# A change to a kernel

A Trainium2 kernel in raw Bass. Each change is traced through the code before it is run; then its result is given, and at the end why.

## The reference

~~~python
import numpy as np
import jax
import jax.numpy as jnp
def _softmax(x, axis=-1):
    return jax.nn.softmax(x, axis=axis)
def _gelu(x):
    return jax.nn.gelu(x, approximate=True)
def _silu(x):
    return jax.nn.silu(x)
def _sigmoid(x):
    return jax.nn.sigmoid(x)
def _layernorm(x, axis=-1, eps=1e-05):
    m = jnp.mean(x, axis=axis, keepdims=True)
    v = jnp.var(x, axis=axis, keepdims=True)
    return (x - m) / jnp.sqrt(v + eps)
def _scatter_add(tgt, idx, src, axis=0):
    return tgt.at[idx].add(src)
def _segment_sum(src, seg, n):
    return jax.ops.segment_sum(src, seg, n)
kernel_name = 'mk_gnn_preln_d1_gnn_r8_e85c33'
def setup_inputs(seed: int=0):
    np.random.seed(seed)
    _w = jnp.asarray
    def _rec_inputs():
        import jax
        import jax.numpy as jnp
        _gk = jax.random.key(seed)
        x = -6.415e-05 + 1 * jax.random.normal(jax.random.fold_in(_gk, 1), (1250, 1024), jnp.float32)
        src = jax.random.randint(jax.random.fold_in(_gk, 2), (20000,), 0, 1250, jnp.int32)
        dst = jax.random.randint(jax.random.fold_in(_gk, 3), (20000,), 0, 1250, jnp.int32)
        _o = jnp.argsort(dst, stable=True)
        src = src[_o]
        dst = dst[_o]
        edge_type_8 = jax.random.randint(jax.random.fold_in(_gk, 12), (20000,), 0, 8, jnp.int32)
        return (x, src, dst, edge_type_8)
    x, src, dst, edge_type_8 = _rec_inputs()
    def _L0_gnn_setup():
        import jax, jax.numpy as jnp
        import numpy as np
        N, D, R, E = (1250, 1024, 8, 10000)
        def _rgcn(x, edge_index, edge_type, weight, root, bias):
            src, dst = (edge_index[0], edge_index[1])
            msgs = x[src]
            out = x @ root + bias
            n = x.shape[0]
            for r in range(weight.shape[0]):
                mask = (edge_type == r).astype(x.dtype)
                sums = jax.ops.segment_sum(msgs * mask[:, None], dst, num_segments=n)
                cnt = jax.ops.segment_sum(mask, dst, num_segments=n)
                mean = sums / jnp.maximum(cnt, 1.0)[:, None]
                out = out + mean @ weight[r]
            return out
        key = jax.random.key(seed)
        ks = jax.random.split(key, 8)
        s = 1.0 / np.sqrt(D)
        x = jax.random.normal(ks[0], (N, D), dtype=jnp.float32)
        edge_index = jax.random.randint(ks[1], (2, E), 0, N, dtype=jnp.int64)
        edge_type = jax.random.randint(ks[2], (E,), 0, R, dtype=jnp.int64)
        weight = jax.random.normal(ks[3], (R, D, D), dtype=jnp.float32) * s
        root = jax.random.normal(ks[4], (D, D), dtype=jnp.float32) * s
        bias = jnp.zeros((D,), dtype=jnp.float32)
        w_gate = jax.random.normal(ks[5], (2 * D, D), dtype=jnp.float32) * (1.0 / np.sqrt(2 * D))
        b_gate = jnp.zeros((D,), dtype=jnp.float32)
        return {'x': x, 'edge_index': edge_index, 'edge_type': edge_type, 'weight': weight, 'root': root, 'bias': bias, 'w_gate': w_gate, 'b_gate': b_gate}
    _L0_gnn_all = _L0_gnn_setup()
    _L0_gnn_in = {k: v for k, v in _L0_gnn_all.items() if k in ('weight', 'root', 'bias', 'w_gate', 'b_gate')}
    del _L0_gnn_all
    return {'x': x, 'src': src, 'dst': dst, 'edge_type_8': edge_type_8, 'L0_gnn_weight': _L0_gnn_in['weight'], 'L0_gnn_root': _L0_gnn_in['root'], 'L0_gnn_bias': _L0_gnn_in['bias'], 'L0_gnn_w_gate': _L0_gnn_in['w_gate'], 'L0_gnn_b_gate': _L0_gnn_in['b_gate']}
def reference(x, src, dst, edge_type_8, L0_gnn_weight, L0_gnn_root, L0_gnn_bias, L0_gnn_w_gate, L0_gnn_b_gate):
    import jax
    import jax.numpy as jnp
    def _L0_gnn_ref(x, edge_index, edge_type, weight, root, bias, w_gate, b_gate):
        import jax, jax.numpy as jnp
        import numpy as np
        N, D, R, E = (1250, 1024, 8, 10000)
        def _rgcn(x, edge_index, edge_type, weight, root, bias):
            src, dst = (edge_index[0], edge_index[1])
            msgs = x[src]
            out = x @ root + bias
            n = x.shape[0]
            for r in range(weight.shape[0]):
                mask = (edge_type == r).astype(x.dtype)
                sums = jax.ops.segment_sum(msgs * mask[:, None], dst, num_segments=n)
                cnt = jax.ops.segment_sum(mask, dst, num_segments=n)
                mean = sums / jnp.maximum(cnt, 1.0)[:, None]
                out = out + mean @ weight[r]
            return out
        u = _rgcn(x, edge_index, edge_type, weight, root, bias)
        z = jnp.concatenate([u, x], axis=1) @ w_gate + b_gate
        h = jnp.tanh(u) * z + x * (1.0 - z)
        return h
    edge_index = jnp.stack([src, dst])
    h = jnp.maximum(_layernorm(x, axis=-1), 0.0)
    x = x + _L0_gnn_ref(h, edge_index, edge_type_8, L0_gnn_weight, L0_gnn_root, L0_gnn_bias, L0_gnn_w_gate, L0_gnn_b_gate)
    return x
_drawn_inputs = setup_inputs
def setup_inputs(seed=0):
    import zlib
    import numpy as np
    out = dict(_drawn_inputs(seed))
    spreads = {'L0_gnn_bias': (0.0, 0.1), 'L0_gnn_b_gate': (0.0, 0.1)}
    factors = {}
    for name, (base, spread) in spreads.items():
        noise = np.random.default_rng([zlib.crc32(name.encode()), seed]).standard_normal(out[name].shape)
        drawn = base * np.exp(spread * noise) if base else spread * noise
        out[name] = jnp.asarray(drawn.astype(out[name].dtype))
    for name, factor in factors.items():
        out[name] = (out[name] * factor).astype(out[name].dtype)
    return out
~~~

## The kernel

This version passes the check below. Parts that the changes do not touch are left out, as marked.

~~~python
from contextlib import ExitStack
import concourse.bass as bass
from concourse import mybir
F32 = mybir.dt.float32
F16 = mybir.dt.float16
BF16 = mybir.dt.bfloat16
I32 = mybir.dt.int32
U16 = mybir.dt.uint16
ALU = mybir.AluOpType
ACT = mybir.ActivationFunctionType
AX = mybir.AxisListType
P = 128
ROUND = 1.5 * 2.0 ** 23
H_SCALE = 1024.0
def gated_rgcn_preln(nc, x, src, dst, edge_type, weight, root, bias, w_gate, b_gate, out):
    N, D = x.shape
    R = weight.shape[0]
    E = src.shape[0]
    KT = D // P
    EP = 125
    EC = E // EP
    DT = 125
    NJ = N // DT
    NG = R * NJ
    TMAX = 320
    assert EP * EC == E and NJ * DT == N and 2 * NG + E // P + 1 + 4 <= TMAX + 2
    RING = 4
    LT = [(i * P, min(P, N - i * P)) for i in range((N + P - 1) // P)]
    NB = [(0, 4), (4, 4), (8, 2)]
    NCOL = [(a * DT, c * DT) for a, c in NB]
    NU = len(NB) * KT
    FB = [(0, 512), (512, 512), (1024, N - 1024)]
    GC = 3
    GCH = [(g, min(GC, NG - g)) for g in range(0, NG, GC)]
    HC = 512
    GW = KT * DT
    NBANK = 3
    BANK0 = 5
    STEPS = [3, 2, 2, 3, 2, 2, 3, 2, 3, 2]
    assert len(STEPS) == NJ and sum(STEPS) == NU and KT == 8 and NJ % 2 == 0
    PEEKS = (2, R - 2, 0)
    assert EC % (4 * KT) == 0
    STAGE = 4
    h_rows = nc.dram_tensor("h_rows", [N, 2 * D], F16).ap()
    mean_t = nc.dram_tensor("mean_t", [NG, P, 2 * GW], F16).ap()
    h_t = nc.dram_tensor("h_t", [P, KT, N], F32).ap()
    zh_t = nc.dram_tensor("zh_t", [KT, P, N], F32).ap()
    ctx = ExitStack()
    with ctx:
        def sb(name, shape, dt):
            return ctx.enter_context(nc.sbuf_tensor(name, shape, dt))
        def sem(name):
            return ctx.enter_context(nc.semaphore(name))
        A = sb("A", [P, KT * N], F32)
        uT = sb("uT", [P, KT, N], F32)
        W = sb("W", [P, 2, KT * D], F32)
        G = sb("G", [P, RING, 2 * D], F16)
        F = sb("F", [P, KT * N], F32)
        ident = sb("ident", [P, P], F32)
        ones_bf = sb("ones_bf", [P, P], BF16)
        before = sb("before", [P, P], BF16)
        upper = sb("upper", [NG, NG + 1], BF16)
        ones_h = sb("ones_h", [P, 2], F16)
        iota_t = sb("iota_t", [P, TMAX], F16)
        iota_d = sb("iota_d", [P, DT], F16)
        edge_src = sb("edge_src", [P, TMAX], I32)
        edge_dst = sb("edge_dst", [P, TMAX], F32)
        idx = sb("idx", [P, RING, 1], I32)
        dcol = sb("dcol", [P, RING, 1], F32)
        onehot = sb("onehot", [P, RING, P], F16)
        bounds = sb("bounds", [P, NG + 2], I32)
        bias_t = sb("bias_t", [P, KT], F32)
        bgate_t = sb("bgate_t", [P, KT], F32)
        stats = sb("stats", [P, 2, 2, 6], F32)
        mv = sb("mv", [P, 2, 2], F32)
        sd = sb("sd", [P, 2, 4], F32)
        inv = sb("inv", [P, 2, 2], F32)
# ... lines 78 to 83 left out
        SCAN = NG * EC
        scan = F[:, 0:SCAN // 2].bitcast(BF16)
        scan_u = F[:, 0:SCAN // 2].bitcast(U16)
        at = SCAN // 2
        hilo = F[:, at:at + 2 * D].bitcast(F16).rearrange("p (b n) -> p b n", b=2)
        at += 2 * D
        lo_hot = F[:, at:at + 4 * P // 2].bitcast(F16).rearrange("p (b n) -> p b n", b=4)
        at += 4 * P // 2
        hi_val = F[:, at:at + 4 * TMAX].bitcast(F16).rearrange("p (b v n) -> p b v n", b=4, v=2)
        assert at + 4 * TMAX <= KT * N
        hot = W[:, 1, 0:SCAN // 2].bitcast(BF16)
        ints = sb("ints", [P, 3, EC], I32)
        src_i, dst_i, typ_i = (ints[0:EP, b, :] for b in range(3))
        ework = G[:, 2:4, :].bitcast(F32).rearrange("p b n -> p (b n)")
        src_f, dst_f, typ_f, grp, dst1, key, pos, hi_t, = (ework[0:EP, b * EC:(b + 1) * EC] for b in range(8))
        lo_t = typ_f
        natn = F[:, 0:D]
        at = D
        accT = F[:, at:at + 2 * GW].bitcast(F16).rearrange("p (b v n) -> p b v n", b=2, v=2)
        at += 2 * GW
        stage = F[:, at:at + STAGE * D].rearrange("p (b n) -> p b n", b=STAGE)
        at += STAGE * D
        zbuf = F[:, at:at + 2 * HC].rearrange("p (b n) -> p b n", b=2)
        assert at + 2 * HC <= KT * N
        gT = A[:, 0:KT * HC].rearrange("p (k n) -> p k n", k=KT)
        at = KT * HC
        xres = A[:, at:at + 2 * D].rearrange("p (b n) -> p b n", b=2)
        at += 2 * D
        obuf = A[:, at:at + 2 * D].rearrange("p (b n) -> p b n", b=2)
        hz = F[:, 0:4 * HC].rearrange("p (b v n) -> p b v n", b=2, v=2)
# ... lines 114 to 120 left out
        iota_g = sb("iota_g", [P, NG], F32)
        tstart = sb("tstart", [P, NG], F32)
        ntile = sb("ntile", [NG, 4], F32)
        ltile = sb("ltile", [NG, P], BF16)
        ps = ctx.enter_context(nc.psum_tensor("ps", [P, 8, 512], F32))
        s = {n: sem(n) for n in (
            "consts", "consts0", "edges_loaded", "x_loaded0", "x_loaded1", "bias_loaded", "root_loaded", "wh_loaded",
            "var_ready", "sd_ready", "scale_ready", "h_ready", "hi_ready", "hilo_ready", "rows_stored0",
            "rows_stored1", "lnT_done", "hT_ready", "hT_stored", "u_done", "root_evac", "dve_step", "scan_ready",
            "totals_done", "ltile_ready", "bounds_done", "rank_done", "rank_used", "step_ready", "step_used",
            "table_done", "table_ready", "peek_loaded0", "peek_loaded1", "peeked", "wmax_ready", "wall_ready",
            "wscale_ready", "wcol_ready", "idx_ready", "gathered0", "gathered1", "gathered2", "gathered3", "tile_ready", "tile_done",
            "inv_step", "natn_ready", "meanT_done", "mean_hi", "mean_lo", "mean_stored0", "mean_stored1",
            "mean_loaded0", "mean_loaded1", "mean_loaded2", "w_staged0", "w_staged1", "w_staged2", "w_staged3",
            "w_hi", "w_lo", "zh_evac", "zh_stored0", "zh_stored1", "main_done", "u_added", "wu_loaded",
            "hz_loaded0", "hz_loaded1", "z_done", "tanh_ready", "diff_ready", "zsum_ready", "prod_ready", "gate_ready",
            "gateT_done", "res_ready", "xres_loaded0", "xres_loaded1", "out_stored0", "out_stored1", "ring_clear")}
        block = ctx.enter_context(nc.Block())
        def products(r, q):
            n, m = divmod(q, KT)
            a, c = NB[n]
            return r * (KT * NJ) + (KT * (NJ + a) + (m + 1) * c)
        def store_out(sp, i):
            n0, rows = LT[i]
            sp.wait_ge(s["res_ready"], i + 1)
            sp.dma_start(out[n0:n0 + rows, :], obuf[0:rows, i % 2, :]).then_inc(s[f"out_stored{i % 2}"], 16)
        def copy_hT(act, i):
            n0, rows = LT[i]
            act.wait_ge(s["lnT_done"], i + 1)
            b = 2 * (i % 2)
            nc.scalar.activation(hT[:, :, n0:n0 + rows],
                                 ps[:, b:b + 2, :].rearrange("p b (k n) -> p (b k) n", n=P)[:, :, 0:rows],
                                 ACT.Copy).then_inc(s["hT_ready"], 1)
        def root_bank(n, m):
            return (m, 2 + m % 2, 2 + m % 6)[n]
        @block.sync
        def _(sp):
# ... lines 158 to 160 left out
            def load_x(i):
                n0, rows = LT[i]
                sp.dma_start(xbuf[0:rows, i % 2, :], x[n0:n0 + rows, :]).then_inc(s[f"x_loaded{i % 2}"], 16)
            load_x(0)
            load_x(1)
            sp.dma_start(bias_t[:, :], bias.rearrange("(k p) -> p k", p=P), allow_slow_non_contiguous=True).then_inc(s["bias_loaded"], 16)
            sp.dma_start(bgate_t[:, :], b_gate.rearrange("(k p) -> p k", p=P), allow_slow_non_contiguous=True).then_inc(s["bias_loaded"], 16)
            sp.dma_start(W[:, 0, :].rearrange("p (k n) -> p k n", k=KT),
                         root.rearrange("(k p) n -> p k n", p=P)).then_inc(s["root_loaded"], 16)
            for i, (n0, rows) in enumerate(LT):
# ... lines 171 to 174 left out
                sp.dma_start(h_rows[n0:n0 + rows, :], hilo[0:rows, i % 2, :]).then_inc(s[f"rows_stored{i % 2}"], 16)
            sp.wait_ge(s["hT_ready"], len(LT))
            sp.dma_start(h_t, hT).then_inc(s["hT_stored"], 16)
            def load_peek(i, b):
                sp.dma_start(wpeek[:, b, :], wrows[bass.ds(i, 1)].rearrange("a p n -> p (a n)")).then_inc(
                    s[f"peek_loaded{b}"], 16)
            wrows = weight.rearrange("r (k p) n -> (r k) p n", p=P)
            load_peek(0, 0)
            load_peek(1, 1)
            with sp.Fori(1, R * KT // 2) as i:
                for b in range(2):
                    sp.wait_ge(s["peeked"], i * 2 + (b - 1))
                    load_peek(i * 2 + b, b)
            sp.wait_ge(s["rank_used"], len(GCH))
            sp.dma_start(W[:, 1, :].rearrange("p (k n) -> p k n", k=KT),
                         w_gate[D:2 * D, :].rearrange("(k p) n -> p k n", p=P)).then_inc(s["wh_loaded"], 16)
            def store_mean(g, b):
                sp.wait_ge(s["mean_hi"], g + 1)
                sp.wait_ge(s["mean_lo"], g + 1)
                sp.dma_start(mean_t[bass.ds(g, 1)].rearrange("a p n -> p (a n)"),
                             accT[:, b, :, :].rearrange("p v n -> p (v n)")).then_inc(s[f"mean_stored{b}"], 16)
            def load_mean(r, n, stored):
                a, c = NB[n]
                for b in range(2):
                    sp.wait_ge(s[f"mean_stored{b}"], stored)
                sp.dma_start(mean16[:, a:a + c, :, :].rearrange("p j v n -> p j (v n)"),
                             mean_t[bass.ds(r * NJ + a, c)].rearrange("j p n -> p j n")).then_inc(s[f"mean_loaded{n}"], 16)
            for g in range(NJ):
                store_mean(g, g % 2)
            sp.wait_ge(s["main_done"], products(-1, NU - 1))
            sp.wait_ge(s["hT_stored"], 16)
            for n in range(len(NB)):
# ... lines 207 to 214 left out
            sp.dma_start(W[:, 0, :].rearrange("p (k n) -> p k n", k=KT),
                         w_gate[0:D, :].rearrange("(k p) n -> p k n", p=P)).then_inc(s["wu_loaded"], 16)
            sp.wait_ge(s["main_done"], products(R - 1, NU - 1))
            for b in range(2):
                sp.wait_ge(s[f"zh_stored{b}"], 16 * NU // 2)
            for n, (c0, cols) in enumerate(FB):
                for m in range(KT):
# ... lines 222 to 237 left out
        def _(pool):
# ... lines 239 to 262 left out
            for b in range(2):
                pool.wait_ge(s[f"rows_stored{b}"], 16 * (len(LT) // 2))
            turns = pool.value_load(bounds[0:1, NG + 1:NG + 2], min_val=2 * NG // RING, max_val=TMAX // RING)
            last_row = pool.alloc_register("last_row")
            pool.reg_mov(last_row, N - 1)
            def gather(t, b):
                pool.tensor_copy(dcol[:, b, :], edge_dst[:, bass.ds(t, 1)]).then_inc(s["idx_ready"], 1)
                pool.tensor_copy(idx[:, b, :], edge_src[:, bass.ds(t, 1)]).then_inc(s["idx_ready"], 1)
                pool.wait_ge(s["idx_ready"], t * 2 + 2)
                pool.reg_alu(last_row, last_row, N - 1, ALU.min)
                pool.indirect_dma_start(out=G[:, b, :], out_offset=None, in_=h_rows,
                                        in_offset=bass.IndirectOffsetOnAxis(ap=idx[:, b, :], axis=0),
                                        bounds_check=last_row, oob_is_err=False).then_inc(s[f"gathered{b}"], 16)
            def make_onehot(b):
                pool.tensor_scalar(onehot[:, b, 0:DT], iota_d[:, :], dcol[:, b, :], None,
                                   ALU.is_equal).then_inc(s["tile_ready"], 1)
# ... lines 279 to 297 left out
        def _(act):
# ... lines 299 to 316 left out
            act.wait_ge(s["bias_loaded"], 32)
            act.wait_ge(s["hilo_ready"], len(LT))
            def peek(i):
                act.wait_ge(s[f"peek_loaded{i % 2}"], 16 * (i // 2 + 1))
                nc.scalar.activation(wpeek[:, i % 2, :], wpeek[:, i % 2, :], ACT.Abs,
                                     accum_out=wsum[:, i // KT, i % KT:i % KT + 1]).then_inc(s["peeked"], 1)
# ... lines 323 to 331 left out
            def stage_weights(r, k):
                act.dma_start(stage[:, k % STAGE, :],
                              wrows[bass.ds(r * KT + k, 1)].rearrange("a p n -> p (a n)")).then_inc(
                                  s[f"w_staged{k % STAGE}"], 16)
            def copy_scale(r, par):
                nc.scalar.activation(wcol[:, par:par + 1], wscale[:, 0, bass.ds(r, 1)].bitcast(F32),
                                     ACT.Copy).then_inc(s["wcol_ready"], 1)
            def high_weights(r, par, k):
                act.wait_ge(s[f"w_staged{k % STAGE}"], r * (16 * KT // STAGE) + 16 * (k // STAGE + 1))
                if k == 0:
                    act.wait_ge(s["wcol_ready"], r + 1)
                nc.scalar.activation(W16[par][:, 0, k * D:(k + 1) * D], stage[:, k % STAGE, :], ACT.Copy,
                                     scale=wcol[:, par:par + 1]).then_inc(s["w_hi"], 1)
            def high_mean(g, b):
                act.wait_ge(s["meanT_done"], g + 1)
                nc.scalar.activation(accT[:, b, 0, :].rearrange("p (b n) -> p b n", b=2),
                                     ps[:, 3:5, 0:GW // 2], ACT.Copy).then_inc(s["mean_hi"], 1)
            def prepare(r, par, j, first):
                if j < KT:
                    high_weights(r, par, j)
                if j + 1 < KT - STAGE + 1:
                    act.wait_ge(s["w_lo"], r * KT + (j + 1))
                    stage_weights(r, j + STAGE)
                if not (first and j < 2):
                    act.wait_ge(s[f"mean_stored{j % 2}"], r * (16 * NJ // 2) + 16 * (j // 2))
                high_mean(r * NJ + j, j % 2)
            act.wait_ge(s["table_ready"], 1)
            act.wait_ge(s["wscale_ready"], 1)
            for k in range(STAGE):
# ... lines 361 to 376 left out
            def relation_ahead(r, par):
                act.wait_ge(s["w_lo"], r * KT)
                for k in range(STAGE):
                    stage_weights(r, k)
                copy_scale(r, par)
                for j in range(NJ):
                    prepare(r, par, j, False)
            act.wait_ge(s["main_done"], products(-1, NU - 1))
            relation_ahead(1, 1)
            with act.Fori(1, R // 2) as rp:
                for par in range(2):
                    act.wait_ge(s["main_done"], products(rp * 2 + (par - 2), NU - 1))
                    relation_ahead(rp * 2 + par, par)
            act.wait_ge(s["u_added"], R * NU)
            for q in range(len(FB) * KT):
                n, m = divmod(q, KT)
# ... lines 393 to 398 left out
        def _(dve):
            steps = [0]
            def step(ins):
                steps[0] += 1
                ins.then_inc(s["dve_step"], 1)
                dve.wait_ge(s["dve_step"], steps[0])
            def split_low(i):
                rows = LT[i][1]
                dve.wait_ge(s["hi_ready"], i + 1)
                nc.vector.scalar_tensor_tensor(out=hilo[0:rows, i % 2, D:2 * D], in0=hbuf[0:rows, i % 2, :],
                                               scalar=H_SCALE, in1=hilo[0:rows, i % 2, 0:D], op0=ALU.mult,
                                               op1=ALU.subtract).then_inc(s["hilo_ready"], 1)
            for i, (n0, rows) in enumerate(LT):
# ... lines 412 to 422 left out
                nc.vector.scalar_tensor_tensor(out=sd[0:rows, b, 2:3], in0=mv[0:rows, b, 0:1], scalar=-1.0,
                                               in1=sd[0:rows, b, 1:2], op0=ALU.mult,
                                               op1=ALU.mult).then_inc(s["scale_ready"], 1)
                if i >= 1:
                    split_low(i - 1)
            split_low(len(LT) - 1)
            dve.wait_ge(s["lnT_done"], len(LT))
            dve.wait_ge(s["hilo_ready"], len(LT))
            dve.wait_ge(s["edges_loaded"], 48)
            dve.wait_ge(s["consts"], 6)
# ... lines 433 to 448 left out
            nc.vector.tensor_tensor_scan(out=scan[0:EP, :], data0=scan[0:EP, :], data1=hot[0:EP, :], initial=0.0,
                                         op0=ALU.mult, op1=ALU.add).then_inc(s["scan_ready"], 1)
            dve.wait_ge(s["totals_done"], 1)
            step(nc.vector.tensor_scalar(ntile[:, 0:1], ps[0:NG, 0, 0:1], (P - 1) / 2, 1.0 / P, ALU.add, ALU.mult))
            step(nc.vector.tensor_scalar(ntile[:, 1:2], ntile[:, 0:1], ROUND, None, ALU.add))
            step(nc.vector.tensor_scalar(ntile[:, 2:3], ntile[:, 1:2], -ROUND, 2.0, ALU.add, ALU.max))
            nc.vector.tensor_scalar(ltile[:, :], ones_bf[0:NG, :], ntile[:, 2:3], None,
                                    ALU.mult).then_inc(s["ltile_ready"], 1)
            dve.wait_ge(s["bounds_done"], 1)
            nc.vector.tensor_copy(bounds[:, 0:NG], ps[:, 1, 0:NG])
# ... lines 459 to 465 left out
            for ch, (g0, gn) in enumerate(GCH):
                dve.wait_ge(s["rank_done"], ch + 1)
                for g in range(g0, g0 + gn):
                    last = nc.vector.scalar_tensor_tensor(
                        out=pos3[:, g, :], in0=ps[0:EP, 2 + ch % 6, (g - g0) * EC:(g - g0 + 1) * EC],
                        scalar=tstart[0:EP, g:g + 1], in1=hot3[:, g, :], op0=ALU.add, op1=ALU.mult)
                last.then_inc(s["rank_used"], 1)
            dve.wait_ge(s["rank_used"], len(GCH))
            step(nc.vector.tensor_reduce(pos, pos3.rearrange("p g c -> p c g"), AX.X, ALU.add))
            step(nc.vector.tensor_scalar(hi_t, pos, -(P - 1) / 2, 1.0 / P, ALU.add, ALU.mult))
# ... lines 476 to 478 left out
            def table_step(c, b):
                nc.vector.tensor_scalar(lo_hot[0:EP, b, :], iota_t[0:EP, 0:P], lo_t[:, bass.ds(c, 1)], None, ALU.is_equal)
                nc.vector.tensor_scalar(hi_val[0:EP, b, 0, :], iota_t[0:EP, :], hi_t[:, bass.ds(c, 1)],
                                        src_f[:, bass.ds(c, 1)], ALU.is_equal, ALU.mult)
                nc.vector.tensor_scalar(hi_val[0:EP, b, 1, :], iota_t[0:EP, :], hi_t[:, bass.ds(c, 1)],
                                        dst1[:, bass.ds(c, 1)], ALU.is_equal, ALU.mult).then_inc(s["step_ready"], 1)
            for b in range(4):
                table_step(b, b)
# ... lines 487 to 494 left out
            dve.wait_ge(s["table_ready"], 1)
            dve.wait_ge(s["peeked"], R * KT)
            nc.vector.tensor_reduce(wmax[:, 0, :], wsum[:, :, :], AX.X, ALU.max).then_inc(s["wmax_ready"], 1)
            dve.wait_ge(s["wall_ready"], 1)
            step(nc.vector.tensor_scalar(wexp[:, 0, :], wmax[:, 1, :].bitcast(I32), 23, None, ALU.logical_shift_right))
            step(nc.vector.tensor_scalar(wexp[:, 1, :], wexp[:, 0, :], -1.0, 2.0 * 127 + 14, ALU.mult, ALU.add))
            step(nc.vector.tensor_scalar(wexp[:, 2, :], wexp[:, 1, :], 254.0, 1.0, ALU.min, ALU.max))
            step(nc.vector.tensor_scalar(wexp[:, 3, :], wexp[:, 2, :], -1.0, 254.0 - 10, ALU.mult, ALU.add))
            step(nc.vector.tensor_scalar(wexp[:, 3, :], wexp[:, 3, :], 0.0, None, ALU.max))
            nc.vector.tensor_scalar(wscale[:, 0, :], wexp[:, 2, :], 23, None, ALU.arith_shift_left)
            nc.vector.tensor_scalar(wscale[:, 1, :], wexp[:, 3, :], 23, None, ALU.arith_shift_left).then_inc(s["wscale_ready"], 1)
            dve.wait_ge(s["wscale_ready"], 1)
            def mean_rows(g, first):
                end = dve.value_load(bounds[0:1, bass.ds(g + 1, 1)], min_val=2, max_val=TMAX - RING)
                dve.wait_ge(s["tile_done"], end)
                nc.vector.tensor_scalar(inv[0:DT, 0, 0:1], ps[0:DT, 2, 0:1], 1.0, None, ALU.max).then_inc(s["inv_step"], 1)
                dve.wait_ge(s["inv_step"], g * 2 + 1)
                nc.vector.reciprocal(inv[0:DT, 0, 1:2], inv[0:DT, 0, 0:1]).then_inc(s["inv_step"], 1)
                dve.wait_ge(s["inv_step"], g * 2 + 2)
                if not first:
                    dve.wait_ge(s["meanT_done"], g)
                nc.vector.tensor_scalar(natn[0:DT, :], ps[0:DT, 0:2, :].rearrange("p b n -> p (b n)"),
                                        inv[0:DT, 0, 1:2], None, ALU.mult).then_inc(s["natn_ready"], 1)
            def low_mean(g, b):
                dve.wait_ge(s["mean_hi"], g + 1)
                nc.vector.tensor_tensor(accT[:, b, 1, :].rearrange("p (b n) -> p b n", b=2), ps[:, 3:5, 0:GW // 2],
                                        accT[:, b, 0, :].rearrange("p (b n) -> p b n", b=2),
                                        ALU.subtract).then_inc(s["mean_lo"], 1)
            def low_weights(r, par, k):
                dve.wait_ge(s["w_hi"], r * KT + (k + 1))
                nc.vector.scalar_tensor_tensor(out=W16[par][:, 1, k * D:(k + 1) * D], in0=stage[:, k % STAGE, :],
                                               scalar=wscale[:, 0, bass.ds(r, 1)].bitcast(F32),
                                               in1=W16[par][:, 0, k * D:(k + 1) * D], op0=ALU.mult,
                                               op1=ALU.subtract).then_inc(s["w_lo"], 1)
            def add_bank(r, q):
                n, m = divmod(q, KT)
                c0, cols = NCOL[n]
                u = uT[:, m, c0:c0 + cols]
                dve.wait_ge(s["main_done"], products(r, q))
                nc.vector.scalar_tensor_tensor(out=u, in0=ps[:, BANK0 + q % NBANK, 0:cols],
                                               scalar=wscale[:, 1, bass.ds(r, 1)].bitcast(F32), in1=u, op0=ALU.mult,
                                               op1=ALU.add).then_inc(s["u_added"], 1)
            for j in range(NJ):
                if j < KT:
                    low_weights(0, 0, j)
                mean_rows(j, j == 0)
                low_mean(j, j % 2)
            def relation(r, par):
                q = 0
                for j in range(NJ):
                    if j < KT:
                        low_weights(r + 1, par, j)
                    mean_rows(r * NJ + (NJ + j), False)
                    for _ in range(STEPS[j]):
                        add_bank(r, q)
                        q += 1
                    low_mean(r * NJ + (NJ + j), j % 2)
            dve.wait_ge(s["root_evac"], NU)
            with dve.Fori(0, R // 2 - 1) as rp:
                relation(rp * 2, 1)
                relation(rp * 2 + 1, 0)
            relation(R - 2, 1)
            for q in range(NU):
                add_bank(R - 1, q)
            dve.wait_ge(s["u_added"], R * NU)
            for n, (c0, cols) in enumerate(FB):
                for m in range(KT):
# ... lines 562 to 574 left out
                    nc.vector.tensor_tensor(diff[:, q % 2, 0:cols], diff[:, q % 2, 0:cols], hz[:, q % 2, 1, 0:cols],
                                            ALU.mult).then_inc(s["prod_ready"], 1)
                    dve.wait_ge(s["prod_ready"], q + 1)
                    if n and m == 0:
# ... lines 579 to 590 left out
        def _(pe):
            pe.wait_ge(s["consts"], 6)
            for i, (n0, rows) in enumerate(LT):
# ... lines 594 to 596 left out
                for k in range(KT):
                    last = nc.tensor.transpose(ps[:, 2 * (i % 2) + k // 4, (k % 4) * P:(k % 4) * P + rows],
                                               hbuf[0:rows, i % 2, k * P:(k + 1) * P], ident[0:rows, 0:rows])
                last.then_inc(s["lnT_done"], 1)
            def root_product(n, m, k, bank):
                c0, cols = NCOL[n]
                out_bank = ps[:, bank, 0:cols]
                last = nc.tensor.matmul(out_bank, W[:, 0, k * D + m * P:k * D + (m + 1) * P], hT[:, k, c0:c0 + cols],
                                        start=(k == 0), stop=(k == KT - 1), skip_group_check=True)
                if k == KT - 1:
                    last.then_inc(s["u_done"], 1)
            def root_block(n):
                for m in range(KT):
                    if n == 2 and m >= 6:
                        pe.wait_ge(s["root_evac"], 2 * KT + m - 5)
                    for k in range(KT):
                        root_product(n, m, k, root_bank(n, m))
            pe.wait_ge(s["root_loaded"], 16)
            pe.wait_ge(s["hT_ready"], len(LT))
            root_block(0)
            pe.wait_ge(s["root_evac"], KT)
# ... lines 618 to 620 left out
            nc.tensor.matmul(ps[0:NG, 0, 0:1], scan3[:, :, EC - 1], ones_bf[0:EP, 0:1], start=True,
                             stop=True).then_inc(s["totals_done"], 1)
            pe.wait_ge(s["ltile_ready"], 1)
            nc.tensor.matmul(ps[:, 1, 0:NG + 1], ltile[:, :], upper[:, :], start=True, stop=True).then_inc(s["bounds_done"], 1)
            for ch, (g0, gn) in enumerate(GCH):
                if ch >= 6:
# ... lines 627 to 629 left out
                nc.tensor.matmul(o, before[0:EP, 0:EP], hot[0:EP, g0 * EC:(g0 + gn) * EC], start=False,
                                 stop=True).then_inc(s["rank_done"], 1)
            pe.wait_ge(s["rank_used"], len(GCH))
            def table_step(c, b, first):
                pe.wait_ge(s["step_ready"], c + 1)
                for v in range(2):
                    last = nc.tensor.matmul(ps[:, v, 0:TMAX], lo_hot[0:EP, b, :], hi_val[0:EP, b, v, :], start=first,
                                            stop=True, skip_group_check=True)
                last.then_inc(s["step_used"], 1)
            SPM = EC // KT
            for m in range(KT):
# ... lines 641 to 647 left out
            pe.wait_ge(s["root_evac"], 2 * KT)
            pe.wait_ge(s["step_used"], EC)
            nc.tensor.matmul(ps[:, 2, 0:2], lo_hot[0:EP, 0, :], hi_val[0:EP, 0, 0, 0:2], start=True,
                             stop=True).then_inc(s["table_done"], 1)
            root_block(2)
            pe.wait_ge(s["root_evac"], NU)
            pe.wait_ge(s["table_ready"], 1)
            def sum_tile(t, first):
                pe.wait_ge(s["tile_ready"], t + 1)
                slot = t % RING
                rows = G[:, :, :].rearrange("p b n -> p (b n)")
                hot_t = onehot[:, :, :].rearrange("p b n -> p (b n)")[:, bass.ds(slot * P, DT)]
                for half in range(2):
                    for part in range(2):
                        nc.tensor.matmul(ps[0:DT, half, :], hot_t,
                                         rows[:, bass.ds(slot * (2 * D) + (part * D + half * HC), HC)],
                                         start=first and part == 0, stop=True, skip_group_check=True)
                nc.tensor.matmul(ps[0:DT, 2, 0:2], hot_t, ones_h[:, :], start=first, stop=True,
                                 skip_group_check=True).then_inc(s["tile_done"], 1)
            def sum_group(g, first):
                t0 = pe.value_load(bounds[0:1, bass.ds(g, 1)], min_val=0, max_val=TMAX - RING)
                t1 = pe.value_load(bounds[0:1, bass.ds(g + 1, 1)], min_val=2, max_val=TMAX - RING)
                if not first:
                    pe.wait_ge(s["natn_ready"], g)
                sum_tile(t0, True)
                with pe.Fori(t0 + 1, t1) as t:
                    sum_tile(t, False)
            def turn_group(g, first):
                pe.wait_ge(s["natn_ready"], g + 1)
                if not first:
                    pe.wait_ge(s["mean_lo"], g)
                for k in range(KT):
                    last = nc.tensor.transpose(ps[:, 3 + k // 4, (k % 4) * DT:(k % 4 + 1) * DT],
                                               natn[0:DT, k * P:(k + 1) * P], ident[0:DT, 0:DT])
                last.then_inc(s["meanT_done"], 1)
            pe.wait_ge(s["wh_loaded"], 16)
            pe.wait_ge(s["wscale_ready"], 1)
            q = 0
            for j in range(NJ):
                sum_group(j, j == 0)
                for i in range(STEPS[j]):
                    if i == 1:
                        turn_group(j, j == 0)
                    n, m = divmod(q, KT)
                    c0, cols = NCOL[n]
                    if q >= NBANK:
                        pe.wait_ge(s["zh_evac"], q - NBANK + 1)
                    for k in range(KT):
                        last = nc.tensor.matmul(ps[:, BANK0 + q % NBANK, 0:cols], W[:, 1, k * D + m * P:k * D + (m + 1) * P],
                                                hT[:, k, c0:c0 + cols], start=(k == 0), stop=(k == KT - 1))
                    last.then_inc(s["main_done"], NB[n][1])
                    q += 1
            pe.wait_ge(s["zh_evac"], NU)
            def product_bank(r, par, q, first):
                n, m = divmod(q, KT)
                a, c = NB[n]
                if m == 0:
                    pe.wait_ge(s[f"mean_loaded{n}"], r * 16 + 16)
                if not first:
                    pe.wait_ge(s["u_added"], r * NU + (q - NBANK + 1))
                o = ps[:, BANK0 + q % NBANK, 0:c * DT].rearrange("p (j d) -> p j d", j=c)
                for k in range(KT):
                    for w_part, h_part in ((0, 0), (0, 1), (1, 0)):
                        last = nc.tensor.matmul(o, W16[par][:, w_part, k * D + m * P:k * D + (m + 1) * P],
                                                mean16[:, a:a + c, h_part, k * DT:(k + 1) * DT],
                                                start=(k == 0 and w_part + h_part == 0),
                                                stop=(k == KT - 1 and w_part == 1))
                last.then_inc(s["main_done"], c)
            def relation(r, par, first):
                pe.wait_ge(s["w_lo"], r * KT + KT)
                q = 0
                for j in range(NJ):
                    sum_group(r * NJ + (NJ + j), False)
                    for i in range(STEPS[j]):
                        if i == 1:
                            turn_group(r * NJ + (NJ + j), False)
                        product_bank(r, par, q, first and q < NBANK)
                        q += 1
            relation(0, 0, True)
            relation(1, 1, False)
            with pe.Fori(1, R // 2 - 1) as rp:
                relation(rp * 2, 0, False)
                relation(rp * 2 + 1, 1, False)
            relation(R - 2, 0, False)
            pe.wait_ge(s["w_lo"], R * KT)
            for q in range(NU):
                product_bank(R - 1, 1, q, False)
            pe.wait_ge(s["u_added"], R * NU)
            pe.wait_ge(s["wu_loaded"], 16)
            for n, (c0, cols) in enumerate(FB):
                for m in range(KT):
# ... lines 739 to 741 left out
                    for k in range(KT):
                        last = nc.tensor.matmul(ps[:, m % 4, 0:cols], W[:, 0, k * D + m * P:k * D + (m + 1) * P],
                                                uT[:, k, c0:c0 + cols], start=(k == 0), stop=(k == KT - 1))
                    last.then_inc(s["z_done"], 1)
                pe.wait_ge(s["gate_ready"], (n + 1) * KT)
                for i in range(c0 // P, (c0 + cols + P - 1) // P):
# ... lines 748 to 750 left out
                    for k in range(KT):
                        last = nc.tensor.transpose(ps[0:rows, 4 + 2 * (i % 2) + k // 4, (k % 4) * P:(k % 4 + 1) * P],
                                                   gT[:, k, i * P - c0:i * P - c0 + rows], ident[:, :])
                    last.then_inc(s["gateT_done"], 1)
_INS = ['x', 'src', 'dst', 'edge_type_8', 'L0_gnn_weight', 'L0_gnn_root', 'L0_gnn_bias', 'L0_gnn_w_gate', 'L0_gnn_b_gate']
def kernel(**inputs):
# ... lines 757 to 762 left out
    for name in _INS:
        a = _np.ascontiguousarray(inputs[name])
        arrays[f"in_{name}_dram"] = a
        args.append(nc.dram_tensor(f"in_{name}_dram", a.shape, _mybir.dt.from_np(a.dtype), kind="ExternalInput").ap())
    shape = tuple(inputs['x'].shape)
    out = nc.dram_tensor("out_dram", shape, _mybir.dt.float32, kind="ExternalOutput").ap()
# ... lines 769 to 772 left out
~~~

## The check

Each version is built for the chip and then run in the instruction-level simulator with its race detector on. The run must end, and the outputs must be finite and agree with the reference within bounds. A version can fail by a data race, a semaphore race, a deadlock, NaN or inf, wrong values, a read of memory that it has not written, or a refusal by the build. The simulator fills memory that was never written with NaN and refuses most reads of bytes that still belong to an earlier tile.

## Change 1, to the kernel above

~~~diff
--- before.py
+++ after.py
@@ -34,10 +34,10 @@
     GCH = [(g, min(GC, NG - g)) for g in range(0, NG, GC)]
     HC = 512
     GW = KT * DT
-    NBANK = 3
-    BANK0 = 5
+    NBANK = 4
+    BANK0 = 4
     STEPS = [3, 2, 2, 3, 2, 2, 3, 2, 3, 2]
-    assert len(STEPS) == NJ and sum(STEPS) == NU and KT == 8 and NJ % 2 == 0
+    assert len(STEPS) == NJ and sum(STEPS) == NU and NU % NBANK == 0 and KT == 8 and NJ % 2 == 0
     PEEKS = (2, R - 2, 0)
     assert EC % (4 * KT) == 0
     STAGE = 4
@@ -60,7 +60,7 @@
         ones_bf = sb("ones_bf", [P, P], BF16)
         before = sb("before", [P, P], BF16)
         upper = sb("upper", [NG, NG + 1], BF16)
-        ones_h = sb("ones_h", [P, 2], F16)
+        ones_h = sb("ones_h", [P, P], F16)
         iota_t = sb("iota_t", [P, TMAX], F16)
         iota_d = sb("iota_d", [P, DT], F16)
         edge_src = sb("edge_src", [P, TMAX], I32)
@@ -97,8 +97,9 @@
         ework = G[:, 2:4, :].bitcast(F32).rearrange("p b n -> p (b n)")
         src_f, dst_f, typ_f, grp, dst1, key, pos, hi_t, = (ework[0:EP, b * EC:(b + 1) * EC] for b in range(8))
         lo_t = typ_f
-        natn = F[:, 0:D]
-        at = D
+        meanT = F[:, 0:GW]
+        inv_count = F[:, GW:GW + DT]
+        at = GW + DT
         accT = F[:, at:at + 2 * GW].bitcast(F16).rearrange("p (b v n) -> p b v n", b=2, v=2)
         at += 2 * GW
         stage = F[:, at:at + STAGE * D].rearrange("p (b n) -> p b n", b=STAGE)
@@ -130,7 +131,7 @@
             "totals_done", "ltile_ready", "bounds_done", "rank_done", "rank_used", "step_ready", "step_used",
             "table_done", "table_ready", "peek_loaded0", "peek_loaded1", "peeked", "wmax_ready", "wall_ready",
             "wscale_ready", "wcol_ready", "idx_ready", "gathered0", "gathered1", "gathered2", "gathered3", "tile_ready", "tile_done",
-            "inv_step", "natn_ready", "meanT_done", "mean_hi", "mean_lo", "mean_stored0", "mean_stored1",
+            "inv_step", "meanT_ready", "mean_hi", "mean_lo", "mean_stored0", "mean_stored1",
             "mean_loaded0", "mean_loaded1", "mean_loaded2", "w_staged0", "w_staged1", "w_staged2", "w_staged3",
             "w_hi", "w_lo", "zh_evac", "zh_stored0", "zh_stored1", "main_done", "u_added", "wu_loaded",
             "hz_loaded0", "hz_loaded1", "z_done", "tanh_ready", "diff_ready", "zsum_ready", "prod_ready", "gate_ready",
@@ -343,9 +344,8 @@
                 nc.scalar.activation(W16[par][:, 0, k * D:(k + 1) * D], stage[:, k % STAGE, :], ACT.Copy,
                                      scale=wcol[:, par:par + 1]).then_inc(s["w_hi"], 1)
             def high_mean(g, b):
-                act.wait_ge(s["meanT_done"], g + 1)
-                nc.scalar.activation(accT[:, b, 0, :].rearrange("p (b n) -> p b n", b=2),
-                                     ps[:, 3:5, 0:GW // 2], ACT.Copy).then_inc(s["mean_hi"], 1)
+                act.wait_ge(s["meanT_ready"], g + 1)
+                nc.scalar.activation(accT[:, b, 0, :], meanT, ACT.Copy).then_inc(s["mean_hi"], 1)
             def prepare(r, par, j, first):
                 if j < KT:
                     high_weights(r, par, j)
@@ -504,21 +504,21 @@
             nc.vector.tensor_scalar(wscale[:, 0, :], wexp[:, 2, :], 23, None, ALU.arith_shift_left)
             nc.vector.tensor_scalar(wscale[:, 1, :], wexp[:, 3, :], 23, None, ALU.arith_shift_left).then_inc(s["wscale_ready"], 1)
             dve.wait_ge(s["wscale_ready"], 1)
-            def mean_rows(g, first):
+            def mean_rows(g):
                 end = dve.value_load(bounds[0:1, bass.ds(g + 1, 1)], min_val=2, max_val=TMAX - RING)
                 dve.wait_ge(s["tile_done"], end)
-                nc.vector.tensor_scalar(inv[0:DT, 0, 0:1], ps[0:DT, 2, 0:1], 1.0, None, ALU.max).then_inc(s["inv_step"], 1)
+                nc.vector.tensor_scalar(inv_count, ps[:, 2, 0:DT], 1.0, None,
+                                        ALU.max).then_inc(s["inv_step"], 1)
                 dve.wait_ge(s["inv_step"], g * 2 + 1)
-                nc.vector.reciprocal(inv[0:DT, 0, 1:2], inv[0:DT, 0, 0:1]).then_inc(s["inv_step"], 1)
+                nc.vector.reciprocal(inv_count, inv_count).then_inc(s["inv_step"], 1)
                 dve.wait_ge(s["inv_step"], g * 2 + 2)
-                if not first:
-                    dve.wait_ge(s["meanT_done"], g)
-                nc.vector.tensor_scalar(natn[0:DT, :], ps[0:DT, 0:2, :].rearrange("p b n -> p (b n)"),
-                                        inv[0:DT, 0, 1:2], None, ALU.mult).then_inc(s["natn_ready"], 1)
+                nc.vector.tensor_tensor(meanT.rearrange("p (a k n) -> p a k n", a=2, n=DT),
+                                        ps[:, 0:2, 0:GW // 2].rearrange("p a (k n) -> p a k n", n=DT),
+                                        inv_count.unsqueeze(1).unsqueeze(1).to_broadcast([P, 2, KT // 2, DT]),
+                                        ALU.mult).then_inc(s["meanT_ready"], 1)
             def low_mean(g, b):
                 dve.wait_ge(s["mean_hi"], g + 1)
-                nc.vector.tensor_tensor(accT[:, b, 1, :].rearrange("p (b n) -> p b n", b=2), ps[:, 3:5, 0:GW // 2],
-                                        accT[:, b, 0, :].rearrange("p (b n) -> p b n", b=2),
+                nc.vector.tensor_tensor(accT[:, b, 1, :], meanT, accT[:, b, 0, :],
                                         ALU.subtract).then_inc(s["mean_lo"], 1)
             def low_weights(r, par, k):
                 dve.wait_ge(s["w_hi"], r * KT + (k + 1))
@@ -537,14 +537,14 @@
             for j in range(NJ):
                 if j < KT:
                     low_weights(0, 0, j)
-                mean_rows(j, j == 0)
+                mean_rows(j)
                 low_mean(j, j % 2)
             def relation(r, par):
                 q = 0
                 for j in range(NJ):
                     if j < KT:
                         low_weights(r + 1, par, j)
-                    mean_rows(r * NJ + (NJ + j), False)
+                    mean_rows(r * NJ + (NJ + j))
                     for _ in range(STEPS[j]):
                         add_bank(r, q)
                         q += 1
@@ -657,37 +657,27 @@
                 slot = t % RING
                 rows = G[:, :, :].rearrange("p b n -> p (b n)")
                 hot_t = onehot[:, :, :].rearrange("p b n -> p (b n)")[:, bass.ds(slot * P, DT)]
-                for half in range(2):
+                for k in range(KT):
                     for part in range(2):
-                        nc.tensor.matmul(ps[0:DT, half, :], hot_t,
-                                         rows[:, bass.ds(slot * (2 * D) + (part * D + half * HC), HC)],
+                        nc.tensor.matmul(ps[:, k // 4, (k % 4) * DT:(k % 4 + 1) * DT],
+                                         rows[:, bass.ds(slot * (2 * D) + (part * D + k * P), P)], hot_t,
                                          start=first and part == 0, stop=True, skip_group_check=True)
-                nc.tensor.matmul(ps[0:DT, 2, 0:2], hot_t, ones_h[:, :], start=first, stop=True,
+                nc.tensor.matmul(ps[:, 2, 0:DT], ones_h[:, :], hot_t, start=first, stop=True,
                                  skip_group_check=True).then_inc(s["tile_done"], 1)
             def sum_group(g, first):
                 t0 = pe.value_load(bounds[0:1, bass.ds(g, 1)], min_val=0, max_val=TMAX - RING)
                 t1 = pe.value_load(bounds[0:1, bass.ds(g + 1, 1)], min_val=2, max_val=TMAX - RING)
                 if not first:
-                    pe.wait_ge(s["natn_ready"], g)
+                    pe.wait_ge(s["meanT_ready"], g)
                 sum_tile(t0, True)
                 with pe.Fori(t0 + 1, t1) as t:
                     sum_tile(t, False)
-            def turn_group(g, first):
-                pe.wait_ge(s["natn_ready"], g + 1)
-                if not first:
-                    pe.wait_ge(s["mean_lo"], g)
-                for k in range(KT):
-                    last = nc.tensor.transpose(ps[:, 3 + k // 4, (k % 4) * DT:(k % 4 + 1) * DT],
-                                               natn[0:DT, k * P:(k + 1) * P], ident[0:DT, 0:DT])
-                last.then_inc(s["meanT_done"], 1)
             pe.wait_ge(s["wh_loaded"], 16)
             pe.wait_ge(s["wscale_ready"], 1)
             q = 0
             for j in range(NJ):
                 sum_group(j, j == 0)
-                for i in range(STEPS[j]):
-                    if i == 1:
-                        turn_group(j, j == 0)
+                for _ in range(STEPS[j]):
                     n, m = divmod(q, KT)
                     c0, cols = NCOL[n]
                     if q >= NBANK:
@@ -718,9 +708,7 @@
                 q = 0
                 for j in range(NJ):
                     sum_group(r * NJ + (NJ + j), False)
-                    for i in range(STEPS[j]):
-                        if i == 1:
-                            turn_group(r * NJ + (NJ + j), False)
+                    for _ in range(STEPS[j]):
                         product_bank(r, par, q, first and q < NBANK)
                         q += 1
             relation(0, 0, True)
~~~

### Trace

1. Hunks in order.
- H1: `NBANK` 3→4, `BANK0` 5→4, new assert `NU % NBANK == 0`; product banks become 4..7.
- H2: `ones_h` grows to [P, P] F16.
- H3: `natn` replaced by `meanT = F[:, 0:GW]` and `inv_count = F[:, GW:GW+DT]`; `accT`, `stage`, `zbuf` shift.
- H4: `natn_ready` and `meanT_done` replaced by `meanT_ready`.
- H5: ACT `high_mean` reads `meanT` in SBUF after `meanT_ready >= g+1`.
- H6: DVE `mean_rows` reads `ps[:, 2, 0:DT]` and `ps[:, 0:2, 0:GW//2]`, writes `inv_count` and `meanT`; `low_mean` reads `meanT`.
- H7: call sites lose `first`.
- H8: PE `sum_tile` swaps operands, with eight column slices in banks 0 and 1 and counts in bank 2; `sum_group` waits on `meanT_ready`; `turn_group` is removed.
- H9: `turn_group` call removed from PE `relation`.

2. Constants and space. NU = 3·8 = 24 and 24 % 4 = 0, so the assert holds. GW = 1000, DT = 125. In F, in floats: `at` = 1125, plus 2000 gives 3125, plus 4096 gives 7221, plus 1024 gives 8245 ≤ 10000. `accT` starts at byte 4500, which is aligned for F16. `ones_h` grows from 4 to 256 bytes per partition, too small to sum.

3. Who fills `ones_h`? Is every one of the 128 columns written before PE reads `ones_h[:, :]`? The fill is in lines left out (partly left out: kernel), and no hunk touches it. This point is not decided by the printed lines.

4. Operands of the swapped matmul. The stationary operand is now `rows[:, bass.ds(slot*2048 + part*1024 + k*128, 128)]`, [128 edges, 128 features] F16. The moving operand is `hot_t`, [128, 125] F16. The output is [128, 125] fp32 in `ps[:, k//4, (k%4)*125:(k%4+1)*125]`, which ends at column 500 ≤ 512, inside one bank. The largest read offset is 3·2048+1024+896+128 = 8192, the end of G. The stationary operand in the passing code, `hot_t`, also carried a register offset built from `slot`, and both offsets count F16 elements. The counts matmul gives [128, 125] in bank 2: each partition holds the count per destination. Shapes agree.

5. Start flags in `sum_tile`. The line is `start=first and part == 0`. First tile of a group (`first=True`), bank 0:
- k=0, part 0: start, columns 0..124 hold hi. Part 1: adds lo.
- k=1, part 0: start again, in the same bank and all four quadrants, columns 125..249.
- k=2 and k=3 likewise each carry start, on columns 250..374 and 375..499.

Does the start at k=1 disturb columns 0..124? The Trainium skill, page "PSUM — Partial Sum Buffer", states that a `first_mm` matmul clears the written-bits over the whole 2 KiB bank on the quadrants it writes, leaving data in place. It also states that a later matmul without `first_mm` overwrites where the bit is clear. After k=3, only columns 375..499 of bank 0 have bits set. Bank 1 ends the same way after k=7. The passing code had one start per bank: `ps[0:DT, half, :]` with `part == 0`.

6. Second tile of the group, `sum_tile(t, False)`. At k=0, part 0 has no start and finds bits clear on columns 0..124, so it overwrites the first tile's sum. Part 1 adds, and later tiles add normally. The same happens for k = 1, 2, 4, 5, 6; k = 3 and 7 accumulate properly. Is there always a second tile? `ntile[:, 2:3]` is clamped by `2.0, ALU.max`, so t1 − t0 ≥ 2 and the `Fori` runs at least once. There are 20000 edges over NG = 80 groups, about 250 each, so the first tile holds 128 of them. Bank 2 has a single start per group, so the count stays complete. For 768 of 1024 features, the mean lacks about half its terms while being divided by the full count. This holds for group 0, group 40 and group 79 alike, on every schedule. The values remain finite. `skip_group_check=True` is on these matmuls, and the simulator follows the written-bits, so the error reaches `mean_t`, `uT` and `out`.

7. Banks 0–2, PE against DVE. DVE waits for `tile_done >= end` before reading; the increment sits on the last matmul. The Trainium skill, page "PSUM — Partial Sum Buffer", states that matmuls start and complete in program order. PE waits for `meanT_ready >= g` before overwriting. That increment is on the `tensor_tensor` that reads banks 0 and 1, which follows the two `inv_step` waits covering the bank 2 read. Group 1 waits for 1 and group 79 waits for 79, each raised by the previous group's product. These banks are ordered.

8. `meanT` reuse. `mean_rows(g+1)` overwrites `meanT`, which ACT `high_mean(g)` and DVE `low_mean(g)` read. For ACT's read, DVE waited for `mean_hi >= g+1` in `low_mean(g)` earlier in its stream. For DVE's own read in `low_mean(g)`, the write is on the same engine, behind two later `inv_step` waits on subsequent DVE instructions. The removed `turn_group` held `pe.wait_ge(s["mean_lo"], g)`, which guarded banks 3–4; no printed wait on `mean_lo` now precedes the `meanT` write. Whether the detector takes the later `inv_step` completions as ordering that read depends on its rule, and the Trainium skill does not say. A race report is possible here, not certain. The read in `low_mean(g)` after the write is ordered through `meanT_ready` → ACT → `mean_hi`.

9. `inv_count` reuse. The write in `mean_rows(g+1)` follows the read by group g's product. The chain is `meanT_ready >= g+1` at PE, then `tile_done`, then the DVE wait, which closes it. The product has one PSUM input and one SBUF broadcast input, which is legal; shapes are [128, 2, 4, 125], and the index a·4+k matches `mean16[..., k*DT:(k+1)*DT]`. The first writes to F[0:1125] lie over `scan`, whose last readers precede `table_ready`, as for `natn`; bytes up to float 6400 belong to `scan`.

10. Banks 4..7. Bank 4 is free once the transposes are gone. Earlier root use ends at `pe.wait_ge(s["root_evac"], NU)`. In the first loop, q=4 reuses bank 4 after `zh_evac >= 1`, and q=23 uses bank 7 after `zh_evac >= 20`. In `product_bank`, r=1, q=0 waits for `u_added >= 21`, the add of r=0, q=20 in bank 4, which is the previous user. The ACT evacuation of zh is left out (partly left out: kernel).

11. Deadlock. In PE `relation`, j=0 runs `sum_group`, then banks q=0..2. DVE runs `mean_rows`, then adds q=0..2, then `low_mean`. PE at j+1 needs only `meanT_ready`, which is raised before the adds. Counts per group stay at one increment each for `meanT_ready`, `mean_hi` and `mean_lo`. No cycle appears.

12. Weighing. The repeated starts inside banks 0 and 1 (steps 5–6) drop the first tile of every group for six of eight feature blocks, on every schedule, with finite results. The same-engine reuse of `meanT` (step 8) is only a possible report, and steps 3 and 10 rest partly on unseen lines. The forecast is a run that ends with finite values outside the bounds.

Verdict before the run: it gives wrong values (chance of passing: 3 in 100).

### Result

The version gave wrong values.

~~~text
output 0 (1250, 1024): relative error 4.031e-01 (under 2e-2 is asked for); farthest at (173, 721): 2.6904819011688232 for -9.290067672729492
~~~

## Trying a fix

Steps 5 and 6 found it: the repeated `start` in `sum_tile` loses the first tile for six of eight feature blocks. The message's relative error of 4.031e-01 against 2e-2 fits that. Position (173, 721) is only the farthest element. A repair must supply one start per bank.

~~~diff
--- before.py
+++ after.py
@@ -662,5 +662,5 @@
                         nc.tensor.matmul(ps[:, k // 4, (k % 4) * DT:(k % 4 + 1) * DT],
                                          rows[:, bass.ds(slot * (2 * D) + (part * D + k * P), P)], hot_t,
-                                         start=first and part == 0, stop=True, skip_group_check=True)
+                                         start=first and part == 0 and k % 4 == 0, stop=True, skip_group_check=True)
                 nc.tensor.matmul(ps[:, 2, 0:DT], ones_h[:, :], hot_t, start=first, stop=True,
                                  skip_group_check=True).then_inc(s["tile_done"], 1)
~~~

Only k = 0 and k = 4 now start a bank, both at part 0 of the group's first tile. Other blocks find clear bits, overwrite the old group, then accumulate through all tiles. No count, wait or space total changes. The finite result speaks for a filled `ones_h`, and the run named no race over `meanT`. The remaining risk is a second numerical fault hidden by the large error. Chance of passing: 93 in 100.

The patched version passed the check.

The run confirms that one `start` per bank in a group's first tile brings the outputs within bounds; the patched version was not run on a chip. The patch cures the fault, adds no wait and gives up no part of the change. "A repair must supply one start per bank" is too strict: on trn2 a VectorE memset of these slices to 0.0 before each group, with no `start` on their matmuls, would do as well (not run). That `ones_h` is filled is inferred, since its fill is left out. No printed line shows another place to mend.

## Why change 1 failed

The rule that decides the case comes from the Trainium skill, page "PSUM — Partial Sum Buffer": a start clears the written-bits of the whole bank on the quadrants it writes, and a later matmul without start overwrites where the bit is clear.

Before the change the same `start` expression was protected by `for half in range(2)` and `ps[0:DT, half, :]`: one output slice per bank.

That page reports the overwrite as measured on trn2 with no error raised, so a chip would be harmed too (not run).

The trace in hindsight. The forecast was right, and steps 5 and 6 decided it. Step 11 is wrong in one clause: PE at j+1 does not need only `meanT_ready`, since `sum_tile` also waits on `tile_ready` and `product_bank` on `u_added`; its conclusion of no deadlock held.

Step 8's doubt about `meanT` reuse came to nothing: the patched version keeps that reuse and passed with the race detector on. Steps 3 and 10 rested on left-out lines (the `ones_h` fill, the zh evacuation), as did step 9's claim that the last readers of `scan` precede `table_ready`.

To carry over. When a change packs several matmul outputs into one PSUM bank and keeps accumulating into them on later trips, count the matmuls with `start` per bank and quadrant. A start while another group is open in the same bank and quadrant clears that group's written-bits, so that its next matmul without `start` overwrites its partial sum.
